# A change to a kernel

A Trainium2 kernel in raw Bass. Each change is traced through the code before it is run; then its result is given, and at the end why.

## The inputs

The reference program's inputs, by name, type and shape:

~~~text
x: float32 [128, 64, 128]
ctx_1024: float32 [128, 64, 128]
mask_Bx1x1xS2_if1: int32 [128, 1, 1, 64]
g_xattn: float32 [2]
g_ffn: float32 [2]
L0_xattn_Wq: float32 [128, 128]
L0_xattn_bq: float32 [128]
L0_xattn_Wk: float32 [128, 128]
L0_xattn_bk: float32 [128]
L0_xattn_Wv: float32 [128, 128]
L0_xattn_bv: float32 [128]
L0_xattn_Wo: float32 [128, 128]
L0_xattn_bo: float32 [128]
L0_ffn_router_w: float32 [8, 128]
L0_ffn_W1: float32 [8, 128, 512]
L0_ffn_b1: float32 [8, 512]
L0_ffn_W2: float32 [8, 512, 128]
L0_ffn_b2: float32 [8, 128]
L1_xattn_Wv: float32 [8, 8]
L1_xattn_Wk: float32 [8, 8]
L1_xattn_Wq: float32 [8, 8]
L1_xattn_Wo: float32 [128, 128]
L1_xattn_bo: float32 [128]
L1_ffn_gate_w: float32 [128, 4]
L1_ffn_gate_b: float32 [4]
L1_ffn_dp_w1: float32 [128, 64]
L1_ffn_dp_b1: float32 [64]
L1_ffn_dp_w2: float32 [64, 1]
L1_ffn_dp_b2: float32 [1]
L1_ffn_ew1: float32 [4, 128, 256]
L1_ffn_eb1: float32 [4, 256]
L1_ffn_ew2: float32 [4, 256, 128]
L1_ffn_eb2: float32 [4, 128]
~~~

## The kernel

This version passes the check below. Parts that the changes do not touch are left out, as marked.

~~~python
import numpy as np
import concourse.bass as bass
from concourse import mybir
from contextlib import ExitStack
F32 = mybir.dt.float32
F32R = mybir.dt.float32r
BF16 = mybir.dt.bfloat16
I32 = mybir.dt.int32
ALU = mybir.AluOpType
ACT = mybir.ActivationFunctionType
AX = mybir.AxisListType.X
P = 128
B, S, DM = 128, 64, 128
H, DK = 16, 8
TOK = B * S
TILES = TOK // P
GROUPS = TILES // 2
GT = 2 * P
VW = 2 * DK + 2
# ... lines 20 to 25 left out
ET = 256
NT = 2 * TOK // ET + E0
# ... lines 28 to 55 left out
def at(u, k, mult=1, add=0, per=2):
    if isinstance(u, int):
        return mult * (per * u + k) + add
    return u * (per * mult) + (mult * k + add)
# ... lines 60 to 68 left out
def carry(touch, value):
    if not isinstance(value, int):
        touch()
class Group:
    def __init__(self, u, k, layer):
        self.u, self.k, self.layer, self.par = u, k, layer, k % 2
    def plus(self, d):
        return Group(self.u, self.k + d, self.layer)
    def real(self):
        return not isinstance(self.u, int) or 0 <= self.k < GROUPS
    def at(self, mult=1, add=0):
        return at(self.u, self.k, mult, add, STEPS)
    def count(self, mult=1, add=0):
        return at(self.u, self.k, mult, add + mult * GROUPS * self.layer, STEPS)
    def half_count(self):
        return self.u * (8 * STEPS) + 16 * (self.k // 2 + 1 + GROUPS // 2 * self.layer)
# ... lines 85 to 98 left out
def ln_step(g):
    return at(g.u, g.k, 1, 3 + g.layer * (GROUPS + 4), STEPS)
def wait(eng, sem, value):
    if not isinstance(value, int) or value > 0:
        eng.wait_ge(sem, value)
def build(nc, A, out):
    with ExitStack() as ctx:
        def sb(name, shape, dt=F32):
            return ctx.enter_context(nc.sbuf_tensor(name, shape, dt))
        def sem(name):
            return ctx.enter_context(nc.semaphore(name))
        ps_s = ctx.enter_context(nc.psum_tensor("ps_s", [P, 4, 512], F32))
        ps_p = ctx.enter_context(nc.psum_tensor("ps_p", [P, 2, 512], F32))
        ps_m = ctx.enter_context(nc.psum_tensor("ps_m", [P, 2, 512], F32))
        x = sb("x", [P, TILES, DM])
        xn3T = sb("xn3T", [P, TOK])
        cst = sb("cst", [P, C_ALL])
        tri = sb("tri", [P, P], BF16)
        ones = sb("ones", [P, P], BF16)
        ind = sb("ind", [P, P], BF16)
        negm = sb("negm", [P, TILES, S], BF16)
        neg_id = sb("neg_id", [P, P], F32R)
        mrow = [sb(f"mrow{i}", [P, 2, S], BF16) for i in range(2)]
        mxh = [sb(f"mxh{i}", [P, 2, 8], F32R) for i in range(2)]
        mxl = [sb(f"mxl{i}", [P, 2, 8], F32R) for i in range(2)]
        wq = [sb(f"wq{i}", [P, DM]) for i in range(2)]
        wk = [sb(f"wk{i}", [P, DM]) for i in range(2)]
        wv = [sb(f"wv{i}", [P, DM]) for i in range(2)]
        wo = [sb(f"wo{i}", [P, DM]) for i in range(2)]
        bcol = sb("bcol", [P, 3])
        bo = [sb(f"bo{i}", [P, DM]) for i in range(2)]
        orow = [sb(f"orow{i}", [P, DM]) for i in range(2)]
# ... lines 131 to 143 left out
        c2 = sb("c2", [P, E1, DM])
        ctxg = [sb(f"ctxg{i}", [P, 4, 2, S]) for i in range(2)]
        xn = [sb(f"xn{i}", [P, 2, DM]) for i in range(2)]
        xnT = [sb(f"xnT{i}", [P, GT]) for i in range(2)]
        qT = [sb(f"qT{i}", [P, GT]) for i in range(2)]
        bkm = sb("bkm", [P, 4])
        Kbd = [sb(f"Kbd{i}", [P, 4, 4, S]) for i in range(2)]
        Vbd = [sb(f"Vbd{i}", [P, 4, 8, VW]) for i in range(2)]
        Pr = [sb(f"Pr{i}", [P, 4, 512]) for i in range(2)]
        mx = [sb(f"mx{i}", [P, 4, 8]) for i in range(2)]
        PT = [sb(f"PT{i}", [P, 512]) for i in range(4)]
        rden = sb("rden", [P, 2, 8, 2])
        On = [sb(f"On{i}", [P, 2, DM]) for i in range(2)]
        OT = [sb(f"OT{i}", [P, GT]) for i in range(2)]
        xc = [sb(f"xc{i}", [P, 2, DM]) for i in range(2)]
        xn2 = [sb(f"xn2{i}", [P, 2, DM]) for i in range(2)]
        xn2T = [sb(f"xn2T{i}", [P, GT]) for i in range(2)]
# ... lines 161 to 191 left out
        moved = Pr[1][:, 0, 0:2 * TILES].rearrange("p (s n) -> p s n", s=2)
        cge = Pr[0][:, 2, 0:E0 * TOK // ET].rearrange("p (e n) -> p e n", e=E0)
        tge, tjump = (Pr[0][0:1, i, 0:NT * (E0 - 1)].rearrange("p (n e) -> p n e", e=E0 - 1) for i in range(2))
        tef = sb("tef", [1, NT])
        trf = sb("trf", [1, NT])
        last = sb("last", [1, 1])
        tei = sb("tei", [1, NT], I32)
        tri_row = sb("tri_row", [1, NT], I32)
# ... lines 200 to 207 left out
        def late(col, n):
            return xn3T[:, col:col + n]
# ... lines 210 to 214 left out
        b2s = [late(EX + 6 * ET + DM * i, DM) for i in range(4)]
        EX += 6 * ET + 4 * DM + 2 * F0
        b2a = late(EX, E0 * DM)
        d_all = late(EX + E0 * DM, TILES * E0).rearrange("p (t e) -> p t e", e=E0)
        xn2r = late(0, 2 * STEPS * DM).rearrange("p (s t d) -> p s t d", s=STEPS, t=2)
        assert 2 * STEPS * DM + TILES * S <= EX and EX + E0 * DM + TILES * E0 <= TOK
        mask_in = late(2 * STEPS * DM, TILES * S)
        maskn = mask_in.bitcast(I32).rearrange("p (t k) -> p t k", t=TILES)
        b1s = [sb(f"b1s{i}", [P, FB0]) for i in range(4)]
        ysb = [w1a[:, 2 * GT * i:2 * GT * (i + 1)].rearrange("p (s t d) -> p s t d", s=2, t=2) for i in range(2)]
        gi = [sb(f"gi{i}", [P, 4], I32) for i in range(2)]
        t1 = sb("t1", [P, 2, HD1])
        t2 = sb("t2", [P, 2, HD1])
        z_all = sb("z_all", [P, TILES])
        gl = sb("gl", [P, TILES, E1])
        big = [Pr[i][:, 0:2, :].rearrange("p a (t e f) -> p (a t) e f", e=E1, f=E1) for i in range(2)]
        sel = Pr[0][:, 2, 0:TILES * E1].rearrange("p (t e) -> p t e", e=E1)
        we = sb("we", [P, TILES, E1])
        ent, ent2, gmx, kt = (sb(n, [P, TILES]) for n in ("ent", "ent2", "gmx", "kt"))
        hD = [Kbd[i][:, :, :, :].rearrange("p a b k -> p (a b k)").rearrange("p (f t) -> p f t", f=FB1)
# ... lines 235 to 240 stand in the diff
        blk = cst[:, C_BLK:C_BLK + 4]
        desc = cst[:, C_DESC:C_DESC + E0]
        base = cst[:, C_BASE:C_BASE + E0]
        bank6, bank7 = ps_m[:, 0, :], ps_m[:, 1, :]
        lg_bank, kq_bank, rk_bank, v_bank = (ps_s[:, i, :] for i in range(4))
        ones_ready, arrays_in = sem("ones_ready"), sem("arrays_in")
# ... lines 247 to 252 stand in the diff
            "tanh_done", "consts_done", "wo_scaled", "bv_done", "orow_done"))
        lnq_st, lnq_mv, xn_ready = (sem(n) for n in ("lnq_st", "lnq_mv", "xn_ready"))
        lnf_st, lnf_mv, xn2_ready = (sem(n) for n in ("lnf_st", "lnf_mv", "xn2_ready"))
        ln_ve, ln_rs = sem("ln_ve"), sem("ln_rs")
        xt_done, kq_done, v_done, s_done, pt_done, pv_done = (sem(n) for n in (
            "xt_done", "kq_done", "v_done", "s_done", "pt_done", "pv_done"))
        ot_done, out_done, xt2_done, lg_done, rk_done = (sem(n) for n in (
            "ot_done", "out_done", "xt2_done", "lg_done", "rk_done"))
        xnT_ready, kq_ready, v_ready = (sem(n) for n in ("xnT_ready", "kq_ready", "v_ready"))
        max_done, sub_done, exp_done, pt_ready = (sem(n) for n in ("max_done", "sub_done", "exp_done", "pt_ready"))
        high_done, low_done, less_done = (sem(n) for n in ("high_done", "low_done", "less_done"))
        rec_done, on_ready, ot_ready, xc_ready, x1_ready = (sem(n) for n in (
            "rec_done", "on_ready", "ot_ready", "xc_ready", "x1_ready"))
        xn2T_ready, lg_read, gate_step = (sem(n) for n in ("xn2T_ready", "lg_read", "gate_step"))
        route, hot_ready, rank_read, seen_ready, pos_ready = (sem(n) for n in (
            "route", "hot_ready", "rank_read", "seen_ready", "pos_ready"))
        scattered = [sem(f"scattered{i}") for i in range(STEPS)]
        place2, place_ready, move_step = sem("place2"), sem("place_ready"), sem("move_step")
        cnt_done, cnti_ready, plan_step, plan_ready, zeros_in = (sem(n) for n in (
            "cnt_done", "cnti_ready", "plan_step", "plan_ready", "zeros_in"))
        dexp_done, w_step, w_ready = (sem(n) for n in ("dexp_done", "w_step", "w_ready"))
        rows_in = [sem(f"rows_in{i}") for i in range(4)]
        rows_out = [sem("rows_out0"), sem("rows_out1")]
        w1_ready, w2_ready, xinT_ready, yo_ready = (sem(n) for n in ("w1_ready", "w2_ready", "xinT_ready", "yo_ready"))
        b2_ready = sem("b2_ready")
        et_done, h_done, gelu_done, y_done = (sem(n) for n in ("et_done", "h_done", "gelu_done", "y_done"))
        gathered = [sem("gathered0"), sem("gathered1")]
        gi_ready, comb_step, comb_done = (sem(n) for n in ("gi_ready", "comb_step", "comb_done"))
        ent_step, ent_act, gates_step, gates_act, gates_ready = (sem(n) for n in (
            "ent_step", "ent_act", "gates_step", "gates_act", "gates_ready"))
        xinTh_ready, w1l_ready = sem("xinTh_ready"), sem("w1l_ready")
        v_in = sem("v_in")
        v1_split, x_split, order_step = sem("v1_split"), sem("x_split"), sem("order_step")
        h1_done, relu_done, y1_done, acc_b, acc_y, out_st = (sem(n) for n in (
# ... lines 287 to 297 left out
        def bank_free(pe, bank, g, name):
            names = jobs(bank, g)
            i = [n for n, _ in names].index(name)
# ... lines 301 to 308 left out
        def scores_read(pe, g, q):
            last = g if g.real() else Group(0, GROUPS - 1, g.layer)
# ... lines 311 to 314 left out
        def steps(eng, layer, step):
            for s in range(-4, GROUPS + 4):
                step(Group(0, s, layer))
        def router_due(g, off, at_once=None):
# ... lines 319 to 321 left out
            for end, start in SPREAD.items():
                if g.k == start - 3 - off:
                    return Group(0, end, g.layer)
            for end, start in AT_ONCE.items():
                if at_once is not None and g.k == start + at_once:
                    return Group(0, end, g.layer)
            return None
        def sl(t, n=1):
            return slice(t, t + n) if isinstance(t, int) else bass.ds(t, n)
        block = ctx.enter_context(nc.Block())
# ... lines 332 to 342 stand in the diff
                        rows = slice(DK * h, DK * h + DK)
                        sp.dma_start(Kbd[g.par][rows, :, h % 4, :],
                                     A["ctxT"][rows, tokens].rearrange("p (b i k) -> p b i k", b=4, i=2)[:, :, 0, :]
                                     ).then_inc(kbd_in[g.par], 16)
            xv = A["x"].rearrange("(t p) d -> p t d", p=P)
            sp.dma_start(x[:, 0:8, :], xv[:, 0:8, :]).then_inc(x_in0, 16)
            for dst, src in ((cst[:, :], A["consts"]), (wk[0][:, :], A["L0_xattn_Wk"]),
                             (wq[0][:, :], A["L0_xattn_Wq"]), (bcol[:, :], A["bcol"])):
                sp.dma_start(dst, src).then_inc(arrays_in, 16)
            load_ctx(Group(0, 0, 0))
            for dst, src in ((wv[0][:, :], A["L0_xattn_Wv"]), (gates[:, :], A["gates"].partition_broadcast(P)),
                             (wo[0][:, :], A["L0_xattn_Wo"]),
                             (bo[0][:, :], A["L0_xattn_bo"].partition_broadcast(P))):
                sp.dma_start(dst, src).then_inc(setup_in, 16)
            load_ctx(Group(0, 1, 0))
            sp.dma_start(x[:, 8:TILES, :], xv[:, 8:TILES, :]).then_inc(x_in1, 16)
            sp.wait_ge(mask_clear, 1)
            for r in range(4):
                sp.dma_start(maskn[32 * r:32 * r + 2, :, :],
                             A["mask"].rearrange("(t b) k -> b t k", b=2)).then_inc(late_in, 16)
            for dst, src in ((wr0[:, :], A["wr0"]),
                             (bo[1][:, :], A["L1_xattn_bo"].partition_broadcast(P)), (wo[1][:, :], A["wo1"]),
                             (wq[1][:, :], A["wq1"]), (wk[1][:, :], A["wk1"]), (wv[1][:, :], A["wv1"]),
                             (wr1[:, :], A["wr1"]),
                             (gb1[:, :], A["L1_ffn_gate_b"].partition_broadcast(P)),
                             (db1[:, :], A["L1_ffn_dp_b1"].partition_broadcast(P)),
                             (dw2[:, :], A["dw2"].partition_broadcast(P)),
                             (db2[:, :], A["L1_ffn_dp_b2"].partition_broadcast(P))):
                sp.dma_start(dst, src).then_inc(late_in, 16)
            def step(g):
                if g.plus(2).real() and (g.layer or g.k >= 0):
                    load_ctx(g.plus(2))
                if g.layer == 0 and g.k == 3:
                    for dst, src in ((b1a[:, :], A["b1a"]),
                                     (b2a, A["b2a"].partition_broadcast(P)),
                                     (c1[:, :], A["c1"]),
                                     (c2[:, :, :].rearrange("p e d -> p (e d)"), A["c2"].partition_broadcast(P))):
                        sp.dma_start(dst, src).then_inc(experts_in, 16)
                if g.layer == 0 and 4 <= g.k < 4 + E0:
                    e = g.k - 4
                    sp.dma_start(w1a[:, F0 * e:F0 * e + F0], A["L0_ffn_W1"][e, :, :]).then_inc(experts_in, 16)
                    sp.dma_start(w2a[:, F0 * e:F0 * e + F0].rearrange("p (f d) -> p f d", f=FB0),
                                 A["L0_ffn_W2"][e, :, :].rearrange("(f p) d -> p f d", p=P)).then_inc(experts_in, 16)
            steps(sp, 0, step)
            sp.wait_ge(cnti_ready, 1)
            for e in range(E0):
                n = sp.value_load(cnti[0:1, e:e + 1], min_val=0, max_val=TOK)
                sp.dma_start(lists[bass.ds(n + e * RE, ET), :].rearrange("(p b) d -> p (b d)", p=P),
                             zero[:, :]).then_inc(zeros_in, 16)
            sp.wait_ge(zeros_in, 16 * E0)
            sp.wait_ge(plan_ready, 1)
            for slot in scattered:
                sp.wait_ge(slot, 64 * GROUPS // STEPS)
            def load_rows(u, k):
                wait(sp, et_done, at(u, k, 1, -3, 4))
                r = sp.value_load(tri_row[0:1, sl(at(u, k, per=4))], min_val=0, max_val=E0 * RE - ET)
                sp.dma_start(xin[k % 4], lists[bass.ds(r, ET), :].rearrange("(t p) d -> p t d", p=P)).then_inc(
                    rows_in[k % 4], 16)
            def store_rows(u, k):
# ... lines 402 to 415 stand in the diff
            for dst, src in ((v1.rearrange("p (e f) -> p e f", e=E1), A["L1_ffn_ew1"].rearrange("e d f -> d e f")),
                             (v2.rearrange("p (e f d) -> p (e f) d", e=E1, f=FB1),
                              A["L1_ffn_ew2"].rearrange("e (f p) d -> p (e f) d", p=P))):
                sp.dma_start(dst, src).then_inc(v_in, 16)
            sp.wait_ge(wo_scaled, 2)
            steps(sp, 1, step)
            ov = out.rearrange("(t p) d -> p t d", p=P)
            def store_out(c):
                sp.wait_ge(acc_y, c * (4 * E1) + 4 * E1)
                sp.dma_start(ov[:, sl(c * 4, 4), :], x[:, sl(c * 4, 4), :]).then_inc(out_st, 16)
            with sp.Fori(0, TILES // 4) as c:
                store_out(c)
            sp.wait_ge(out_st, 16 * (TILES // 4))
        @block.gpsimd
        def _(pool):
# ... lines 431 to 440 left out
            def rows_plus_constant(g):
                if g.layer == 0:
# ... lines 443 to 450 left out
                nc.gpsimd.tensor_tensor(xc[g.par][:, :, :], x[:, sl(g.at(2), 2), :],
                                        orow[g.layer][:, :].unsqueeze(1).to_broadcast([P, 2, DM]),
                                        ALU.add).then_inc(xc_ready, 1)
            def scatter(g, slots):
                pool.wait_ge(pos_ready, g.block(1))
                pool.wait_ge(xn2_ready, g.count(2, 2))
                carry(lambda: touch(g.par), g.at())
# ... lines 458 to 467 left out
            def split(src, high, low, out_sem, number, spot=0):
                n = src.shape[1]
                none = zero[:, :].unsqueeze(1).to_broadcast([P, n // ET, ET])
# ... lines 471 to 473 left out
                carry(lambda: touch(spot), number)
                nc.gpsimd.tensor_tensor(low, src, high.bitcast(F32), ALU.subtract).then_inc(out_sem, 1)
            def split_chunk(u, k):
# ... lines 477 to 479 left out
                else:
                    pool.wait_ge(xn2T_ready, GROUPS + 2 * k + 2)
                split(xn3T[:, sl(at(u, k, CH), CH)], xh[k], xl[k], x_split, at(u, k, 2, 1), 2 + k)
# ... lines 483 to 488 left out
            def gather(g):
                i = g.par
                wait(pool, comb_done, g.at(2, -2))
                carry(lambda: touch(2), g.at())
# ... lines 493 to 495 left out
                carry(lambda: touch(3), g.at())
# ... lines 497 to 502 left out
            def step(g):
# ... lines 504 to 509 left out
                if g.layer == 0:
# ... lines 511 to 530 left out
            with pool.Fori(0, NT // 4 - 1) as u:
                for k in range(4):
                    low_weights(u, k + 2)
            for k in range(NT - 4, NT - 2):
                low_weights(0, k + 2)
            pool.wait_ge(rows_out[0], 16 * (NT // 2))
            pool.wait_ge(rows_out[1], 16 * (NT // 2))
            pool.wait_ge(place_ready, 1)
            pool.wait_ge(orow_done, 2)
            steps(pool, 1, step)
            pool.wait_ge(xn2T_ready, 2 * GROUPS)
            with pool.Fori(1, TOK // CH // 2) as u:
# ... lines 543 to 545 left out
        def _(act):
            def copy(dst, src, bias=None):
                if bias is None:
                    return nc.scalar.activation(dst, src, ACT.Copy)
                return nc.scalar.activation(dst, src, ACT.Identity, bias=bias)
            def heads_out(g):
                act.wait_ge(ot_done, g.count(1, 1))
                wait(act, out_done, g.count(1, -1))
                copy(OT[g.par][:, :], bank6[:, 0:GT]).then_inc(ot_ready, 1)
            def tokens_in(g):
                act.wait_ge(xt_done, g.count(1, 1))
                wait(act, kq_done, g.count(1, -1))
                copy(xnT[g.par][:, :], bank7[:, 0:GT]).then_inc(xnT_ready, 1)
            def probs_out(g, c):
                act.wait_ge(pt_done, g.count(4, c + 1))
                wait(act, pv_done, g.count(4, c - 3))
                copy(PT[c][:, :], ps_p[:, c % 2, :]).then_inc(pt_ready, 1)
            def exps(g, q):
                if q < 2:
                    act.wait_ge(sub_done, g.count(2, q + 1))
                    src = Pr[g.par][:, q, :]
                else:
                    act.wait_ge(less_done, g.count(2, q - 1))
                    wait(act, pt_done, g.count(4, -4))
                    src = ps_s[:, q, :]
                nc.scalar.activation(Pr[g.par][:, q, :], src, ACT.Exp,
                                     scale=SCALES[g.layer]).then_inc(exp_done, 1)
            def keys_queries(g):
                act.wait_ge(kq_done, g.count(1, 1))
                wait(act, s_done, g.count(4, -4))
                if g.layer == 0:
                    copy(qT[g.par][:, :], kq_bank[:, GT:2 * GT], bcol[:, 0:1])
                    for i in range(4):
                        ins = nc.scalar.activation(Kbd[g.par][:, :, i, :], kq_bank[:, 0:GT].rearrange("p (b k) -> p b k", b=4),
                                                   ACT.Identity, bias=bkm[:, i:i + 1], scale=blk[:, i:i + 1])
                    ins.then_inc(kq_ready, 1)
# ... lines 582 to 589 stand in the diff
                    c = slice(DK * i, DK * i + DK)
                    ins = copy(Vbd[g.par][r, :, :, c], v[r, :, :, :])
                ins.then_inc(v_ready, 1)
            def tokens2(g):
                act.wait_ge(xt2_done, g.count(1, 1))
                wait(act, lg_done, g.count(1, -1))
                if g.layer == 1:
                    copy(xn3T[:, sl(g.at(GT), GT)], bank7[:, 0:GT])
                copy(xn2T[g.par][:, :], bank7[:, 0:GT]).then_inc(xn2T_ready, 1)
            def relu(u, k):
                wait(act, y1_done, u * 4 + (k - 1))
                for f in range(FB1):
                    act.wait_ge(h1_done, u * 8 + (2 * k + f + 1))
                    nc.scalar.activation(hD[k % 2][:, f, :], ps_s[:, (2 * k + f + 1) % 4, :], ACT.Relu,
                                         bias=c1[:, (k % 4) * FB1 + f:(k % 4) * FB1 + f + 1]).then_inc(relu_done, 1)
            def step(g):
                def have(d):
                    return g.plus(d).real()
                def now(work, d, *more):
                    if have(d):
                        work(g.plus(d), *more)
# ... lines 611 to 617 left out
                if g.layer == 0:
# ... lines 619 to 625 left out
                if g.layer == 0:
                    now(keys_queries, 1)
                    now(values, 1)
# ... lines 629 to 631 left out
                else:
                    now(values, 1)
                    now(keys_queries, 1)
                    if g.k == GROUPS + 1:
# ... lines 636 to 643 left out
            def high_rows(u, k):
                act.wait_ge(et_done, at(u, k, 1, 1, 4))
                wait(act, h_done, at(u, k, 2, -2, 4))
                copy(xinTh[k % 2], ps_p[:, k % 2, 0:ET]).then_inc(xinTh_ready, 1)
            def gelu(u, k):
# ... lines 649 to 651 left out
                for f in range(FB0):
                    if f % 2 == 0:
                        act.wait_ge(h_done, at(u, k, 2, 1 + f // 2, 4))
                    nc.scalar.activation(hT[i][:, f, :], ps_s[:, 2 * i + f // 2, ET * (f % 2):ET * (f % 2 + 1)],
                                         ACT.Gelu_apprx_tanh, bias=b1s[k % 4][:, f:f + 1]).then_inc(gelu_done, 1)
            high_rows(0, 0)
            for k in range(4):
                high_rows(0, k + 1)
                gelu(0, k)
            with act.Fori(1, NT // 4 - 1) as u:
                for k in range(4):
                    high_rows(u, k + 1)
                    gelu(u, k)
            for k in range(NT - 4, NT):
# ... lines 666 to 673 stand in the diff
            nc.scalar.activation(ent2[:, :], ent2[:, :], ACT.Exp, scale=-1.0).then_inc(ent_act, 1)
            act.wait_ge(gates_step, 2)
            nc.scalar.activation(we[:, :, :], we[:, :, :], ACT.Exp).then_inc(gates_act, 1)
            act.wait_ge(ent_act, 1)
            nc.scalar.activation(ent2[:, :], ent2[:, :], ACT.Ln, bias=1.0).then_inc(ent_act, 1)
            for k in range(2, E1):
                relu(0, k)
            with act.Fori(1, TILES // 4) as u:
# ... lines 682 to 684 left out
        def _(dve):
# ... lines 686 to 690 left out
            def statistics(g, slot, s_st):
                carry(lambda: touch(slot), g.at())
                for j in range(2):
                    V.bn_stats(st[:, slot + j, :], flat(x[:, sl(g.at(2, j)), :])).then_inc(s_st, 1)
            def moments(g, slot, s_st, s_mv, s_out):
                dve.wait_ge(s_st, g.count(2, 2))
                wait(dve, s_out, g.count(2, 0))
                carry(lambda: touch(slot + 1), g.at())
# ... lines 699 to 705 left out
            def statistics_in(g):
                if g.layer == 0:
# ... lines 708 to 720 left out
            def normalise_mid(g, step_):
                if g.layer == 0:
                    wait(dve, scattered[g.k % STEPS], g.slot_count(1))
                    normalise(g, 0, xn2r[:, g.k % STEPS, :, :], step_, xn2_ready)
                else:
                    wait(dve, xt2_done, g.count(1, -1))
                    normalise(g, 0, xn2[g.par], step_, xn2_ready)
            def residual(g):
                dve.wait_ge(out_done, g.count(1, 1))
                dve.wait_ge(xc_ready, g.count(1, 1))
                V.tensor_tensor(x[:, sl(g.at(2), 2), :], bank6[:, 0:GT].rearrange("p (t d) -> p t d", t=2),
                                xc[g.par][:, :, :], ALU.add).then_inc(x1_ready, 1)
            def per_key(ap):
                return ap.rearrange("p (h k) -> p h k", k=S)
            def maximum(g, q):
                dve.wait_ge(s_done, g.count(4, ORDER.index(q) + 1))
                V.tensor_reduce(mx[g.par][:, q, :], per_key(ps_s[:, q, :]), AX, ALU.max).then_inc(max_done, 1)
            def subtract(g, q):
                dve.wait_ge(max_done, g.count(4, ORDER.index(q) + 1))
                wait(dve, pv_done, g.count(4, -4))
                V.tensor_tensor(per_key(Pr[g.par][:, q, :]), per_key(ps_s[:, q, :]),
                                mx[g.par][:, q, :].unsqueeze(2).to_broadcast([P, 8, S]),
# ... lines 743 to 751 left out
            def heads_view(pr):
                return (bank7, bank6)[pr][:, 0:8 * VW].rearrange("p (j c) -> p j c", j=8)
# ... lines 754 to 757 left out
            def heads(g, pr):
                dve.wait_ge(rec_done, g.count(2, pr + 1))
                wait(dve, ot_done, g.count(1, -1))
                V.tensor_tensor(On[g.par][:, pr, :].rearrange("p (j h d) -> p j h d", j=8, h=2),
                                heads_view(pr)[:, :, 0:2 * DK].rearrange("p j (h d) -> p j h d", h=2),
                                rden[:, pr, :, :].unsqueeze(3).to_broadcast([P, 8, 2, DK]), ALU.mult).then_inc(on_ready, 1)
# ... lines 764 to 769 left out
            def chain(sem_, start):
                n = [0]
                def link(ins):
                    n[0] += 1
                    ins.then_inc(sem_, 1)
                    dve.wait_ge(sem_, start + n[0])
                return link
            def ranked(m):
                return desc.unsqueeze(1).to_broadcast([P, m, E0])
            def per_tile(ap, m):
                return ap[:, 0:m].unsqueeze(2).to_broadcast([P, m, E0])
# ... lines 781 to 801 left out
            def both_choices(g):
                link = chain(route, g.block(0) * ROUTE + 10)
                m, _ = g.block_tiles()
# ... lines 805 to 809 left out
            def route_places(g):
                m, tile0 = g.block_tiles()
                dve.wait_ge(rk_done, g.block(1))
                V.tensor_tensor(rank[:, 0:m, :], rk_bank[:, 0:m * E0].rearrange("p (t e) -> p t e", t=m),
                                base.unsqueeze(1).to_broadcast([P, m, E0]), ALU.add).then_inc(rank_read, 1)
# ... lines 815 to 817 left out
                V.tensor_tensor(rsel[:, :, 0:m, :], hot[:, :, 0:m, :],
                                rank[:, 0:m, :].unsqueeze(1).to_broadcast([P, 2, m, E0]), ALU.mult).then_inc(route, 1)
# ... lines 820 to 832 left out
            def gate_logits(g):
                lg = lg_bank[:, 0:2 * (E1 + HD1)].rearrange("p (t e) -> p t e", t=2)
                dve.wait_ge(lg_done, g.count(1, 1))
                V.tensor_tensor(gl[:, sl(g.at(2), 2), :], lg[:, :, 0:E1],
                                gb1[:, :].unsqueeze(1).to_broadcast([P, 2, E1]), ALU.add)
                V.tensor_tensor(t1[:, :, :], lg[:, :, E1:], db1[:, :].unsqueeze(1).to_broadcast([P, 2, HD1]),
                                ALU.add).then_inc(lg_read, 1)
            def gate_hidden(g):
                dve.wait_ge(lg_read, g.count(1, 1))
                V.scalar_tensor_tensor(t2[:, :, :], t1[:, :, :], 0.0, dw2[:, :].unsqueeze(1).to_broadcast([P, 2, HD1]),
# ... lines 843 to 869 left out
            def step(g):
                def have(d):
                    return g.plus(d).real()
                def now(work, d, *more):
                    if have(d):
                        work(g.plus(d), *more)
# ... lines 876 to 917 left out
                else:
# ... lines 919 to 941 left out
                    if g.k == GROUPS + 1:
                        dve.wait_ge(pt_done, LAST.count(4, 4))
                        dve.wait_ge(gate_step, GROUPS)
# ... lines 945 to 951 left out
            def out_weights():
                dve.wait_ge(setup_in, SETUP)
                dve.wait_ge(tanh_done, 1)
                V.tensor_scalar(wo[0][:, :], wo[0][:, :], tg[:, 0:1], None, ALU.mult).then_inc(wo_scaled, 1)
# ... lines 956 to 959 left out
            def layer1_constants():
                dve.wait_ge(late_in, LATE)
                V.tensor_scalar(negm[:, :, :], maskn, 0, NEG, ALU.is_equal, ALU.mult)
                V.tensor_scalar(wo[1][:, :], wo[1][:, :], tg[:, 1:2], None, ALU.mult).then_inc(wo_scaled, 1)
                V.tensor_scalar(orow[1][:, :], bo[1][:, :], tg[:, 1:2], None, ALU.mult).then_inc(orow_done, 1)
            V.memset(ones[:, :], 1.0).then_inc(ones_ready, 1)
# ... lines 966 to 1008 left out
            V.tensor_copy(place[:, :, :], place[:, :, :]).then_inc(place_ready, 1)
# ... lines 1010 to 1020 left out
            def stage_w1(u, k, e):
# ... lines 1022 to 1025 left out
                wait(dve, yo_ready, at(u, k, 1, -3, 4))
                V.tensor_copy(b2s[k % 4], b2a[:, bass.ds(e * DM, DM)]).then_inc(b2_ready, 1)
# ... lines 1028 to 1030 left out
            def rows_turned(u, k):
                dve.wait_ge(xinTh_ready, at(u, k, 1, 1, 4))
                V.tensor_tensor(xinTl[k % 2], ps_p[:, k % 2, 0:ET], xinTh[k % 2].bitcast(F32), ALU.subtract).then_inc(xinT_ready, 1)
            def rows_made(u, k):
# ... lines 1035 to 1037 left out
                wait(dve, rows_out[i], u * 32 + 16 * (k // 2))
                V.tensor_tensor(yo[i], ps_m[:, i, 0:ET].rearrange("p (t d) -> p t d", t=2),
                                b2s[k % 4].unsqueeze(1).to_broadcast([P, 2, DM]), ALU.add).then_inc(yo_ready, 1)
# ... lines 1041 to 1054 left out
            with dve.Fori(1, NT // 4 - 1) as u:
                for k in range(4):
                    tile_step(u, k)
            for k in range(NT - 4, NT - 1):
                tile_step(0, k)
            tile_step(0, NT - 1, more=False)
            tile_step(0, NT, more=False)
            dve.wait_ge(folded_done, 1)
            V.tensor_copy(wq[1][:, :], bank6[:, 0:DM]).then_inc(folded_ready, 1)
            steps(dve, 1, step)
            link = chain(ent_step, 0)
            dve.wait_ge(gate_step, 2 * GROUPS)
# ... lines 1067 to 1069 left out
            def be(ap):
                return ap.unsqueeze(2).to_broadcast([P, TILES, E1])
# ... lines 1072 to 1089 left out
            def add_expert(u, e):
# ... lines 1091 to 1096 left out
                for t in range(4):
                    tile = flat(x[:, sl(u * 4 + t), :])
                    dve.wait_ge(acc_b, u * 16 + (4 * e + t + 1))
                    V.scalar_tensor_tensor(tile, y_banks[e][:, DM * t:DM * (t + 1)], flat(we[:, sl(u * 4 + t), e:e + 1]), tile,
                                           ALU.mult, ALU.add).then_inc(acc_y, 1)
            with dve.Fori(0, TILES // 4) as u:
# ... lines 1103 to 1105 left out
        def _(pe):
            mm, turn = nc.tensor.matmul, nc.tensor.transpose
            def heads_turned(g):
                bank_free(pe, 6, g.plus(2), "OT")
                pe.wait_ge(on_ready, g.count(2, 2))
                for t in range(2):
                    ins = turn(bank6[:, P * t:P * t + P], On[g.par][:, t, :], ident)
                ins.then_inc(ot_done, 1)
            def scores(g):
# ... lines 1115 to 1117 left out
                ranks_before = router_due(g, -5, 1) if g.layer == 0 else None
# ... lines 1119 to 1122 left out
                if g.layer == 1:
                    pe.wait_ge(kbd_in[g.par], g.u * (8 * (H + 1) * STEPS) + 16 * (H + 1) * (g.k // 2 + 1))
                    carry(lambda: mm(ps_s[:, 2, 0:1], ones[:, :], ones[:, 0:1], start=True, stop=True,
                                     skip_group_check=True), g.at())
                    for q in ORDER:
                        rows = slice(32 * q, 32 * q + 2)
                        mm(ps_s[:, q, :].rearrange("p (t h k) -> p t h k", t=2, h=4), ind[rows, :],
                           mrow[g.par][rows, :, :].unsqueeze(2).to_broadcast([2, 2, 4, S]),
                           start=True, stop=False, skip_group_check=True)
                for b in range(4):
                    for q in ORDER:
                        rows = slice(32 * q, 32 * q + 32)
                        ins = mm(ps_s[S * (b % 2):S * (b % 2) + S, q, GT * (b // 2):GT * (b // 2) + GT],
                                 qT[g.par][rows, S * b:S * b + S], Kbd[g.par][rows, b, :, :].rearrange("p h k -> p (h k)"),
                                 start=(g.layer == 0 and b < 2), stop=True, skip_group_check=True)
                        if b == 3:
                            ins.then_inc(s_done, 1)
            def less_maximum(g, q):
                pe.wait_ge(low_done, g.count(1, 1))
                for part_ in (mxh, mxl):
                    ins = mm(ps_s[:, q, :].rearrange("p (h k) -> p h k", k=S), neg_id[:, :],
                             part_[g.par][:, q - 2, :].unsqueeze(2).to_broadcast([P, 8, S]),
                             start=False, stop=True, skip_group_check=True)
                ins.then_inc(less_done, 1)
            def tokens_turned(g):
                bank_free(pe, 7, g.plus(-1), "XT")
                pe.wait_ge(xn_ready, g.count(2, 2))
                for t in range(2):
                    ins = turn(bank7[:, P * t:P * t + P], xn[g.par][:, t, :], ident)
                ins.then_inc(xt_done, 1)
            def project_out(g):
                bank_free(pe, 6, g.plus(2), "OUT")
                pe.wait_ge(ot_ready, g.count(1, 1))
                for t in range(2):
                    ins = mm(bank6[:, P * t:P * t + P], OT[g.par][:, P * t:P * t + P], wo[g.layer][:, :], start=True, stop=True)
                ins.then_inc(out_done, 1)
            def probs_turned(g, c):
                pr, half = c // 2, c % 2
                pe.wait_ge(exp_done, g.count(4, 4 - 2 * half))
                wait(pe, pt_ready, g.count(4, c - 1))
                for i in range(4):
                    j = 4 * half + i
                    col = GT * pr + P * (j % 2)
                    ins = turn(ps_p[:, c % 2, P * i:P * i + P], Pr[g.par][:, j // 2, col:col + P], ident)
                ins.then_inc(pt_done, 1)
            def probs_by_values(g, c):
# ... lines 1169 to 1171 left out
                pe.wait_ge(pt_ready, g.count(4, c + 1))
                pe.wait_ge(v_ready, g.count(1, 1))
                for i in range(4):
                    j = 4 * half + i
                    for b in range(2):
                        ins = mm((bank7, bank6)[pr][S * b:S * b + S, VW * j:VW * (j + 1)],
                                 PT[c][:, P * i + S * b:P * i + S * b + S], Vbd[g.par][:, 2 * pr + b, j, :],
                                 start=True, stop=True)
                ins.then_inc(pv_done, 1)
            def keys_queries(g):
                wait(pe, sub_done, g.count(2, 0))
                if g.layer == 0:
                    pe.wait_ge(ctx_in[g.par], g.half_count())
                    mm(kq_bank[:, 0:GT], wk[0][:, :], ctxg[g.par][:, :, 0, :], start=True, stop=True)
                pe.wait_ge(xnT_ready, g.count(1, 1))
                mm(kq_bank[:, GT:2 * GT], wq[g.layer][:, :], xnT[g.par][:, :], start=True, stop=True).then_inc(kq_done, 1)
# ... lines 1188 to 1199 stand in the diff
                rows = xn2r[:, g.k % STEPS, :, :] if g.layer == 0 else xn2[g.par]
                for t in range(2):
                    ins = turn(bank7[:, P * t:P * t + P], rows[:, t, :], ident)
                ins.then_inc(xt2_done, 1)
            def logits(g):
                scores_read(pe, g.plus(3), 0)
                pe.wait_ge(xn2T_ready, g.count(1, 1))
                w = (wr0, wr1)[g.layer]
                n = w.shape[1]
                for t in range(2):
                    ins = mm(lg_bank[:, n * t:n * t + n], xn2T[g.par][:, P * t:P * t + P], w[:, :], start=True, stop=True)
                ins.then_inc(lg_done, 1)
            def ranks(g, step_):
                m, _ = g.block_tiles()
# ... lines 1214 to 1217 left out
                mm(o, tri[:, :], hotb[:, 0:m, :], start=True, stop=False, skip_group_check=True)
                for i in range(1, m):
                    mm(o[:, i:, :], ones[:, :], hotb[:, 0:m - i, :], start=False, stop=False, skip_group_check=True)
                mm(o, ones[:, :], seenb[:, :].unsqueeze(1).to_broadcast([P, m, E0]), start=False, stop=True,
                   skip_group_check=True).then_inc(rk_done, 1)
            def warm(n):
                for _ in range(n):
                    mm(ps_p[:, 1, :].rearrange("p (r c) -> p r c", r=4), ones[:, :],
                       ones[:, :].unsqueeze(1).to_broadcast([P, 4, P]), start=True, stop=True)
# ... lines 1227 to 1238 stand in the diff
                    pe.wait_ge(x_split, u * 4 + (2 * c + 2))
                for f in parts:
                    n = 2 * k + f
                    wait(pe, relu_done, u * (4 * E1) + (n - 3))
                    w = slice(F1 * e + P * f, F1 * e + P * f + P)
                    mm(ps_s[:, (n + 1) % 4, :], v1h[:, w], xh[c % 2], start=True, stop=False)
                    mm(ps_s[:, (n + 1) % 4, :], v1h[:, w], xl[c % 2], start=False, stop=False)
                    mm(ps_s[:, (n + 1) % 4, :], v1l[:, w], xh[c % 2], start=False, stop=True).then_inc(h1_done, 1)
            def rows1(u, k):
# ... lines 1248 to 1250 left out
                for t in range(4):
                    for f in range(FB1):
                        c = (e * FB1 + f) * P
                        ins = mm(y_banks[k % 4][:, P * t:P * t + P], hD[k % 2][:, f, P * t:P * t + P], v2[:, c:c + P],
                                 start=(f == 0), stop=(f == FB1 - 1))
                ins.then_inc(y1_done, 1)
            def step(g):
                def now(work, d, *more):
                    if g.plus(d).real():
                        work(g.plus(d), *more)
                if g.layer == 0 and g.k == 3:
                    pe.wait_ge(late_in, LATE)
                if g.layer == 0 and g.k == 1:
                    pe.wait_ge(orow_done, 1)
                if g.layer == 0:
# ... lines 1266 to 1281 left out
                    now(logits, -3)
                    if g.k == -1:
                        pe.wait_ge(consts_done, 1)
                        pe.wait_ge(setup_in, SETUP)
                    now(values, 1)
                    if g.k == 0:
                        bias_row()
                    block = router_due(g, -4, 0)
# ... lines 1290 to 1296 stand in the diff
                    now(probs_turned, -1, 1)
                    now(heads_turned, -2)
                    now(tokens2_turned, -3)
                    now(project_out, -2)
                    now(probs_turned, -1, 2)
                    now(probs_by_values, -1, 0)
                    now(probs_turned, -1, 3)
                    now(probs_by_values, -1, 1)
                    now(less_maximum, 0, 2)
# ... lines 1306 to 1312 stand in the diff
            def experts_first(g):
                if g.k == GROUPS:
                    pe.wait_ge(v1_split, 2)
                    pe.wait_ge(v_in, 16 * 2)
                    pe.wait_ge(exp_done, LAST.count(4, 4))
                    pe.wait_ge(sub_done, LAST.count(2, 2))
                    hidden1(0, 0)
                if g.k == GROUPS + 1:
                    pe.wait_ge(pt_ready, LAST.count(4, 4))
# ... lines 1322 to 1324 left out
            warm(10)
# ... lines 1326 to 1328 left out
            mm(bank6[:, 0:E0], ones[:, :], seenb[:, :], start=True, stop=True).then_inc(cnt_done, 1)
            pe.wait_ge(pos_ready, BLOCKS)
            warm(40)
            def rows_turned(u, k):
# ... lines 1333 to 1335 left out
                for t in range(2):
                    ins = turn(ps_p[:, i, P * t:P * t + P], xin[k % 4][:, t, :], ident)
                ins.then_inc(et_done, 1)
            def hidden(u, k):
# ... lines 1340 to 1343 left out
                for f in range(FB0):
                    o = ps_s[:, 2 * i + f // 2, ET * (f % 2):ET * (f % 2 + 1)]
                    w = slice(P * f, P * f + P)
                    mm(o, w1h[i][:, w], xinTh[i], start=True, stop=False, skip_group_check=True)
                    mm(o, w1h[i][:, w], xinTl[i], start=False, stop=False, skip_group_check=True)
                    ins = mm(o, w1l[i][:, w], xinTh[i], start=False, stop=True, skip_group_check=True)
                    if f % 2:
                        ins.then_inc(h_done, 1)
            def rows_made(u, k):
# ... lines 1353 to 1355 left out
                wait(pe, yo_ready, at(u, k, 1, -1, 4))
                for t in range(2):
                    for f in range(FB0):
                        ins = mm(ps_m[:, i, P * t:P * t + P], hT[i][:, f, P * t:P * t + P], w2s[i][:, P * f:P * f + P],
                                 start=(f == 0), stop=(f == FB0 - 1))
                ins.then_inc(y_done, 1)
            def tile_step(u, k):
                pe_first = isinstance(u, int)
                if not pe_first or k + 1 < NT:
                    rows_turned(u, k + 1)
                if not pe_first or 0 <= k < NT:
                    hidden(u, k)
                if not pe_first or k >= 1:
                    rows_made(u, k - 1)
            pe.wait_ge(cnti_ready, 1)
            pe.wait_ge(xn2T_ready, GROUPS)
            for k in range(-1, 4):
                tile_step(0, k)
            with pe.Fori(1, NT // 4 - 1) as u:
                for k in range(4):
# ... lines 1376 to 1388 stand in the diff
            pe.wait_ge(x1_ready, 2 * GROUPS)
            hidden1(0, 1, (1,))
            for k in range(2, 2 * E1 + 1):
                hidden1(0, k)
                rows1(0, k - 1)
            with pe.Fori(1, TOK // CH // 2 - 1) as u:
                for k in range(1, 2 * E1 + 1):
                    hidden1(u, k)
# ... lines 1397 to 1401 left out
def kernel(**inputs):
# ... lines 1403 to 1405 left out
    def blocks(w):
        d = np.zeros((DM, DM), np.float32)
# ... lines 1408 to 1413 left out
    arrays |= {
        "x": f["x"].reshape(TOK, DM),
        "ctxT": np.broadcast_to(f["ctx_1024"].transpose(2, 0, 1)[:, :, None, :], (DM, B, 2, S)).reshape(DM, 2 * TOK),
        "mask": f["mask_Bx1x1xS2_if1"].reshape(B, S),
# ... lines 1418 to 1432 left out
    ins = {n: nc.dram_tensor(f"in_{n}", v.shape, mybir.dt.from_np(v.dtype), kind="ExternalInput").ap()
           for n, v in arrays.items()}
    out = nc.dram_tensor("out", (TOK, DM), F32, kind="ExternalOutput").ap()
    build(nc, ins, out)
    r = run_bass_kernel_spmd(nc, [{f"in_{n}": v for n, v in arrays.items()}], core_ids=[0])
    return r.results[0]["out"].reshape(B, S, DM)
~~~

## The check

Each version is built for the chip and then run in the instruction-level simulator with its race detector on. The run must end, and the outputs must be finite and agree with the reference within bounds. A version can fail by a data race, a semaphore race, a deadlock, NaN or inf, wrong values, a read of memory that it has not written, or a refusal by the build. The simulator fills memory that was never written with NaN and refuses most reads of bytes that still belong to an earlier tile.

## Change 1, to the kernel above

~~~diff
--- before.py
+++ after.py
@@ -235,6 +235,11 @@
               for i in range(2)]
         y_banks = [ps_p[:, 0, :], ps_p[:, 1, :], ps_m[:, 0, :], ps_m[:, 1, :]]
         LAST = Group(0, GROUPS - 1, 1)
+        homes = ([Pr[i][:, n // 2, GT * (n % 2):GT * (n % 2) + GT] for i in range(2) for n in range(8)]
+                 + [PT[n // 2][:, GT * (n % 2):GT * (n % 2) + GT] for n in range(8)]
+                 + [ctxg[i][:, 2 * n:2 * n + 2, :, :].rearrange("p b i k -> p (b i k)") for i in range(2) for n in range(2)]
+                 + [t[i][:, :, :].rearrange("p t d -> p (t d)") for t in (xn2, On) for i in range(2)])
+        V_ORDER = [*range(8), *range(9, GROUPS // 2), 8]
         lists = nc.dram_tensor("lists", [E0 * RE, DM], F32, kind="Internal").ap()
         louts = nc.dram_tensor("louts", [NT * ET, DM], F32, kind="Internal").ap()
         ident = cst[:, C_ID:C_ID + P]
@@ -247,6 +252,8 @@
         setup_in, late_in, x_in0, x_in1, experts_in = (sem(n) for n in (
             "setup_in", "late_in", "x_in0", "x_in1", "experts_in"))
         ctx_in = [sem("ctx_in0"), sem("ctx_in1")]
+        late_ctx = [sem(f"late_ctx{i}") for i in range(4)]
+        v1_done, v1_kept = sem("v1_done"), sem("v1_kept")
         kbd_in = [sem("kbd_in0"), sem("kbd_in1")]
         folded_done, folded_ready, mask_clear = sem("folded_done"), sem("folded_ready"), sem("mask_clear")
         tanh_done, consts_done, wo_scaled, bv_done, orow_done = (sem(n) for n in (
@@ -332,11 +339,12 @@
         @block.sync
         def _(sp):
             def load_ctx(g):
-                wait(sp, v_done, g.count(1, -1))
                 tokens = sl(g.at(2 * GT), 2 * GT)
-                sp.dma_start(ctxg[g.par][:, :, :, :].rearrange("p b i k -> p (b i k)"),
-                             A["ctxT"][:, tokens]).then_inc(ctx_in[g.par], 16)
-                if g.layer == 1:
+                if g.layer == 0:
+                    wait(sp, v_done, g.count(1, -1))
+                    sp.dma_start(ctxg[g.par][:, :, :, :].rearrange("p b i k -> p (b i k)"),
+                                 A["ctxT"][:, tokens]).then_inc(ctx_in[g.par], 16)
+                else:
                     sp.wait_ge(s_done, g.count(4, -4))
                     sp.dma_start(mrow[g.par][:, :, :], negm[:, sl(g.at(2), 2), :]).then_inc(kbd_in[g.par], 16)
                     for h in range(H):
@@ -402,14 +410,20 @@
                 sp.wait_ge(yo_ready, at(u, k, 1, 1, 4))
                 sp.dma_start(louts[sl(at(u, k, ET, 0, 4), ET), :].rearrange("(t p) d -> p t d", p=P),
                              yo[k % 2]).then_inc(rows_out[k % 2], 16)
-            for k in range(8):
+            def load_late_ctx(n):
+                if n >= 4:
+                    sp.wait_ge(late_ctx[n % 4], 16 * (n // 4))
+                sp.dma_start(homes[n].rearrange("p (b k) -> p b k", b=4),
+                             A["ctxT"][:, 2 * GT * n:2 * GT * n + 2 * GT].rearrange("p (b i k) -> p b i k", b=4, i=2)[:, :, 0, :]
+                             ).then_inc(late_ctx[n % 4], 16)
+            for k in range(NT):
                 load_rows(0, k)
                 if k >= 6:
                     store_rows(0, k - 6)
-            with sp.Fori(2, NT // 4) as u:
-                for k in range(4):
-                    load_rows(u, k)
-                    store_rows(u, k - 6)
+                if k == 6:
+                    sp.wait_ge(place_ready, 1)
+                if k % 2 == 0 and 0 <= k // 2 - 3 < GROUPS:
+                    load_late_ctx(k // 2 - 3)
             for k in range(NT - 6, NT):
                 store_rows(0, k)
             sp.wait_ge(yo_ready, NT)
@@ -582,8 +596,13 @@
                 else:
                     copy(qT[g.par][:, :], kq_bank[:, GT:2 * GT]).then_inc(kq_ready, 1)
             def values(g):
-                act.wait_ge(v_done, g.count(1, 1))
-                v = v_bank[:, 0:GT].rearrange("p (b j d) -> p b j d", b=4, j=8)
+                if g.layer == 0:
+                    act.wait_ge(v_done, g.count(1, 1))
+                    v = v_bank[:, 0:GT]
+                else:
+                    act.wait_ge(v1_kept, V_ORDER.index(g.k // 2) + 1)
+                    v = xn3T[:, GT * g.k:GT * g.k + GT]
+                v = v.rearrange("p (b j d) -> p b j d", b=4, j=8)
                 wait(act, pv_done, g.count(4, -4))
                 for i in range(2):
                     r = slice(S * i, S * i + S)
@@ -666,8 +685,14 @@
                 if k + 1 < NT:
                     high_rows(0, k + 1)
                 gelu(0, k)
-            act.wait_ge(rows_out[0], 16 * (NT // 2))
-            act.wait_ge(rows_out[1], 16 * (NT // 2))
+            for i, n in enumerate(V_ORDER):
+                if n == 9:
+                    act.wait_ge(yo_ready, NT)
+                if n == 8:
+                    act.wait_ge(rows_out[0], 16 * (NT // 2))
+                    act.wait_ge(rows_out[1], 16 * (NT // 2))
+                act.wait_ge(v1_done, i + 1)
+                copy(xn3T[:, 2 * GT * n:2 * GT * n + 2 * GT], ps_s[:, i % 4, :]).then_inc(v1_kept, 1)
             steps(act, 1, step)
             relu(0, 1)
             act.wait_ge(ent_step, 2)
@@ -1188,12 +1213,23 @@
             def values(g):
                 wait(pe, exp_done, g.count(4, -2))
                 pe.wait_ge(ctx_in[g.par], g.half_count())
-                w = wv[g.layer][:, :].rearrange("p (j i d) -> p j i d", j=8, i=2)
+                w = wv[0][:, :].rearrange("p (j i d) -> p j i d", j=8, i=2)
                 for b in range(4):
                     for i in range(2):
                         ins = mm(v_bank[S * i:S * i + S, S * b:S * b + S].rearrange("p (j d) -> p j d", j=8),
                                  ctxg[g.par][:, b, 0, :], w[:, :, i, :], start=True, stop=True)
                 ins.then_inc(v_done, 1)
+            def late_values(i, n):
+                wait(pe, v1_kept, i - 3)
+                w = wv[1][:, :].rearrange("p (j i d) -> p j i d", j=8, i=2)
+                for k in (2 * n, 2 * n + 1):
+                    pe.wait_ge(late_ctx[k % 4], 16 * (k // 4 + 1))
+                    o = ps_s[:, i % 4, GT * (k % 2):GT * (k % 2) + GT]
+                    for b in range(4):
+                        for r in range(2):
+                            ins = mm(o[S * r:S * r + S, S * b:S * b + S].rearrange("p (j d) -> p j d", j=8),
+                                     homes[k][:, S * b:S * b + S], w[:, :, r, :], start=True, stop=True)
+                ins.then_inc(v1_done, 1)
             def tokens2_turned(g):
                 bank_free(pe, 7, g.plus(3), "XT2")
                 pe.wait_ge(xn2_ready, g.count(2, 2))
@@ -1227,12 +1263,6 @@
             def bias_row():
                 pe.wait_ge(wo_scaled, 1)
                 mm(bank6[:, 0:DM], bcol[:, 2:3].to_broadcast([P, P]), wo[0][:, :], start=True, stop=True).then_inc(bv_done, 1)
-            def keep_clock(g, c, n):
-                wait(pe, pt_ready, g.count(4, c - 1))
-                carry(lambda: mm(ps_p[:, c % 2, 0:1], ones[:, :], ones[:, 0:1], start=True, stop=True), g.at())
-                for _ in range(n):
-                    mm(ps_p[:, c % 2, :].rearrange("p (r c) -> p r c", r=4), ones[:, :],
-                       ones[:, :].unsqueeze(1).to_broadcast([P, 4, P]), start=True, stop=True)
             def hidden1(u, k, parts=range(FB1)):
                 e, c = k % E1, k // E1
                 if e == 0 and 0 in parts:
@@ -1290,7 +1320,6 @@
                     if block:
                         ranks(block, g)
                 else:
-                    now(keep_clock, -1, 0, 1)
                     now(probs_turned, -1, 0)
                     now(scores, 0)
                     now(tokens_turned, 1)
@@ -1306,7 +1335,6 @@
                     now(less_maximum, 0, 3)
                     now(probs_by_values, -1, 2)
                     now(logits, -3)
-                    now(values, 1)
                     now(probs_by_values, -1, 3)
                     now(keys_queries, 1)
                     experts_first(g)
@@ -1376,13 +1404,13 @@
                     tile_step(u, k)
             for k in range(NT - 4, NT + 1):
                 tile_step(0, k)
-            pe.wait_ge(yo_ready, NT)
-            pe.wait_ge(wo_scaled, 2)
-            mm(bank6[:, 0:DM], wq[1][:, :], wk[1][:, :], start=True, stop=True).then_inc(folded_done, 1)
+            for i, n in enumerate(V_ORDER):
+                late_values(i, n)
+                if i == 4:
+                    pe.wait_ge(yo_ready, NT)
+                    pe.wait_ge(wo_scaled, 2)
+                    mm(bank6[:, 0:DM], wq[1][:, :], wk[1][:, :], start=True, stop=True).then_inc(folded_done, 1)
             pe.wait_ge(folded_ready, 1)
-            pe.wait_ge(rows_out[0], 16 * (NT // 2))
-            pe.wait_ge(rows_out[1], 16 * (NT // 2))
-            warm(36)
             steps(pe, 1, step)
             pe.wait_ge(xn2T_ready, 2 * GROUPS)
             pe.wait_ge(lg_read, 2 * GROUPS)
~~~

### Trace

1. The diff, hunk by hunk.
- Names: `homes` gives 32 [P,256] areas in `Pr`, `PT`, `ctxg`, `xn2`, `On`. `V_ORDER` is 0..7, 9..15, 8.
- Semaphores: `late_ctx[0..3]`, `v1_done`, `v1_kept`.
- SP `load_ctx`: layer 1 no longer loads `ctxg` or waits on `v_done`.
- SP expert loop: fully unrolled, with a `place_ready` wait at k = 6 and `load_late_ctx`.
- ACT `values`: layer 1 reads `xn3T` after `v1_kept`.
- ACT tail: 16 copies from `ps_s` to `xn3T`; the `rows_out` waits move to n == 8.
- PE: `late_values` is new; `keep_clock`, layer-1 `values`, `warm(36)` and two `rows_out` waits go. The fold moves to i == 4.

2. Shapes. 16 pieces of `Pr`, 8 of `PT`, 4 of `ctxg`, 4 of `xn2`/`On` make 32 = GROUPS. A `ctxg` piece is 2·2·64 = 256 contiguous elements. The DMA source is 512 columns viewed as b=4, i=2, k=64 with i=0 taken, so 256 elements, matching `"p (b k) -> p b k"`. `homes[k][:, S*b:S*b+S]` is batch b's keys. Output `o[S*r.., S*b..]` has the old `v_bank` layout, at partitions 0 or 64. Operands sit in SBUF and output in PSUM. Each matmul's output stays in one bank.

3. Are all 32 contexts loaded? `k % 2 == 0 and 0 <= k // 2 - 3 < GROUPS` gives n=0 at k=6, n=17 at k=40 and n=31 at k=68. That needs NT > 68. NT = 64 + E0, and E0 is in left-out lines. NT is handled in fours. E0 = 8 gives NT = 72, where k=70 would give n=32 and the bound excludes it; `tge` then needs 72·7 = 504 of 512 columns. E0 = 4 would leave n=31 unloaded and PE hung. The upper bound has a purpose only for E0 > 4, so 8 is the likelier reading, though no printed line fixes it.

4. `late_ctx` counts. Load n=4 waits `late_ctx[0] >= 16`, n=31 waits `late_ctx[3] >= 112`. PE for k=0 waits 16, for k=17 waits 80 on `late_ctx[1]`, for k=31 waits 128 on `late_ctx[3]`. Only one DMA per semaphore is in flight, so each full 16 belongs to its transfer. This meets the Trainium skill's DMA page on two DMAs sharing one semaphore.

5. Do the homes still hold live data when written? Before any load, SP waits `plan_ready` and every `scattered`, so layer-0 attention up to group 31 has finished with `Pr`, `PT`, `On` and `ctxg`: the scatter follows `xn2_ready`, which follows residual, `out_done` and `pv_done`. `moved` lies in `Pr[1]` and `cge` in `Pr[0]`; the copy that raises `place_ready` precedes the expert loop on DVE, and SP waits for it at k=6 before n=0. Other aliases could stand in lines 161 to 191 or 200 to 214; those are not visible.

6. Can the `place_ready` wait hang? Its producer precedes `stage_w1` and the tile steps in DVE's stream. SP has by then issued loads 0..6 and store 0, and DVE's producer needs no later SP transfer in the printed lines. It is reached.

7. Unrolled SP loop. Load k waits `et_done` k-2, the store at k=6 is store 0, at k=40 store 34, at k=71 store 65; stores 66..71 follow. Order and counts equal the old Fori form. There are now 72 `value_load` calls instead of 8 plus a loop body. Whether the builder reuses registers for them is not shown; this stays a build risk.

8. PSUM entry to `late_values`. i=0 writes bank 0, i=3 bank 3, with no wait. Expert `hidden` used these banks and ACT's gelu read them. The last `rows_made` multiplies `hT` of tile NT-1, which is ACT's final gelu output; its exact wait is in lines 1353 to 1355. ACT being FIFO, earlier gelus are finished. For i=4 the wait is `v1_kept >= 1`, so copy 0 has left bank 0; i=9 waits 6 (copy 5, bank 1); i=15 waits 12 (copy 11, bank 3). Exact.

9. `xn3T` overwrites. Copies 0..7 cover columns 0..4095, after `v1_done`, which PE raises after its last expert matmul; PE reads of weights and rows there are over. Copies 9..15 cover 4608..8191, where `b2s` and `b2a` may lie, read by DVE until the last `yo` add: `act.wait_ge(yo_ready, NT)` comes first. Copy 8 covers 4096..4607 and waits both `rows_out` totals, as suits `yo`, which DMAs read. Is `yo` there? With FB0 = 4, the EX increment is 1536+512+1024 = 3072. EX starting at 3072 with four `xin` pieces first puts `yo` at exactly 4096. The defining lines are left out, but the split agrees with that.

10. The fold at i=4: bank 6 was read by DVE for `yo`; `yo_ready >= NT` closes it. DVE raises `folded_ready` after its tiles, and PE waits before layer 1. ACT's added wait at n=9 is for DVE tiles, the one at n=8 for SP stores; neither of these two needs PE's later work. No cycle.

11. Layer-1 `values` on ACT. Group 0 waits `v1_kept >= 1`; group 16 and 17 wait 16; group 18 waits `index(9)+1 = 9`; group 31 waits 15. Index i+1 is the copy of n, and columns `GT*g.k` fall in `2*GT*n`. The later `tokens2(g)` writes the same columns, but its input depends on `pv_done(g)`, hence on `v_ready(g)`, so the read is over. Pool's splits wait on `xn2T_ready`.

12. Do homes get overwritten before `late_values` reads them? In layer 1, `Pr`, `PT`, `On` and `xn2` are written only downstream of `s_done`, `pt_done`, `pv_done` or `out_done` of layer 1, which PE raises after all `late_values`. DVE may enter layer 1 early, after i=4, but its first work is on `x`, statistics and `xn`, not on a home.

13. First layer-1 writes of `ps_s`. `keys_queries` waits `xnT_ready`, which ACT produces after all 16 copies; the Trainium skill's PSUM page calls ScalarE strict FIFO, so bank 1 is free. Scores need the ACT-produced inputs too.

14. Removed PE `values` took its `exp_done` wait with it. Bank 3 in `scores(g)` must follow the reads of group g-1. `now(probs_turned, -1, 0)` comes before `scores` and waits `exp_done >= count(4,4)` of g-1, so all four quarters are read; `keep_clock`'s own wait is repeated in `probs_turned`. `v_done` stops at layer 0's total, and its printed layer-1 waiters are gone. `rows_out` on PE guarded no PE access; ACT and Pool hold their own waits.

15. Weighing. No printed line yields a fault. Open are E0, the aliases in hidden lines, and registers for 72 loads. The riskiest new access is ACT writing `xn3T` over expert buffers, closed by `v1_done`, `yo_ready >= NT` and the `rows_out` waits before n=8. A pass is forecast.

Verdict before the run: it passes the check (chance of passing: 77 in 100).

### Result

The version passed the check. It also gave the right result on a Trainium2 chip.

## Why change 1 passed

A near version failed with a data race:

~~~text
PsumBankConflict: PSUM bank conflict (core 0): Activation READ(ps_s) and the earlier PE WRITE(ps_s) both use PSUM bank 0, partitions 0-31, and nothing orders them: the earlier instruction is PE instruction #4541 and engine Activation is only synchronized with PE instructions through #4534.
Prior Instruction I-16923 :  PE Matmult out=[dt.float32@ps_s_set+448:[[2048, 64], [1, 64]]] in=[dt.float32@wv1_set:[[128, 128], [16, 8], [1, 8]], dt.float32@Pr0_set+448:[[2048, 128], [1, 64]]] start_tensor_calc=True stop_tensor_calc=True tile_size=(128, 64) tile_position=(0, 0) 
[cut]
~~~

From that version to this one (the hunks that bear on the fault; 2 others are left out):

~~~diff
--- before.py
+++ after.py
@@ -240,5 +240,5 @@
                  + [ctxg[i][:, 2 * n:2 * n + 2, :, :].rearrange("p b i k -> p (b i k)") for i in range(2) for n in range(2)]
                  + [t[i][:, :, :].rearrange("p t d -> p (t d)") for t in (xn2, On) for i in range(2)])
-        V_ORDER = [*range(16), *range(18, GROUPS), 16, 17]
+        V_ORDER = [*range(8), *range(9, GROUPS // 2), 8]
         lists = nc.dram_tensor("lists", [E0 * RE, DM], F32, kind="Internal").ap()
         louts = nc.dram_tensor("louts", [NT * ET, DM], F32, kind="Internal").ap()
@@ -687,11 +687,11 @@
                 gelu(0, k)
             for i, n in enumerate(V_ORDER):
-                if n == 18:
+                if n == 9:
                     act.wait_ge(yo_ready, NT)
-                if n == 16:
+                if n == 8:
                     act.wait_ge(rows_out[0], 16 * (NT // 2))
                     act.wait_ge(rows_out[1], 16 * (NT // 2))
                 act.wait_ge(v1_done, i + 1)
-                copy(xn3T[:, GT * n:GT * n + GT], ps_s[:, i // 2 % 4, GT * (i % 2):GT * (i % 2) + GT]).then_inc(v1_kept, 1)
+                copy(xn3T[:, 2 * GT * n:2 * GT * n + 2 * GT], ps_s[:, i % 4, :]).then_inc(v1_kept, 1)
             steps(act, 1, step)
             relu(0, 1)
@@ -1221,12 +1221,13 @@
                 ins.then_inc(v_done, 1)
             def late_values(i, n):
-                wait(pe, v1_kept, i - 7)
-                pe.wait_ge(late_ctx[n % 4], 16 * (n // 4 + 1))
+                wait(pe, v1_kept, i - 3)
                 w = wv[1][:, :].rearrange("p (j i d) -> p j i d", j=8, i=2)
-                o = ps_s[:, i // 2 % 4, GT * (i % 2):GT * (i % 2) + GT]
-                for b in range(4):
-                    for r in range(2):
-                        ins = mm(o[S * r:S * r + S, S * b:S * b + S].rearrange("p (j d) -> p j d", j=8),
-                                 homes[n][:, S * b:S * b + S], w[:, :, r, :], start=True, stop=True)
+                for k in (2 * n, 2 * n + 1):
+                    pe.wait_ge(late_ctx[k % 4], 16 * (k // 4 + 1))
+                    o = ps_s[:, i % 4, GT * (k % 2):GT * (k % 2) + GT]
+                    for b in range(4):
+                        for r in range(2):
+                            ins = mm(o[S * r:S * r + S, S * b:S * b + S].rearrange("p (j d) -> p j d", j=8),
+                                     homes[k][:, S * b:S * b + S], w[:, :, r, :], start=True, stop=True)
                 ins.then_inc(v1_done, 1)
             def tokens2_turned(g):
~~~

The easiest place to break is the handover of `ps_s` from PE to ACT. `late_values(i, n)` fills both 256-column halves of bank `i % 4`, from `homes[2n]` and `homes[2n+1]`, and raises `v1_done` once, after the second half. ACT waits `i + 1` and reads the whole bank with `ps_s[:, i % 4, :]`. PE returns to that bank only after `wait(pe, v1_kept, i - 3)`: at i = 4 it needs copy 0, at i = 15 copy 11. While ACT reads one bank, PE can write only the other three.

The near version signalled per half. Its `v1_done` reached 1 after columns 0 to 255 of bank 0. ACT then read them while PE, at i = 1, wrote columns 256 to 511 of the same bank; `i - 7` held nothing back. The message names that write: `ps_s_set+448` from `Pr0_set+448` is `homes[1]`, b = 3, r = 0. With eight matmuls per call, #4534 ends i = 0 and #4541 is the seventh of i = 1.

The deciding rule is in the message and the Trainium skill's page on PSUM: two engines on one bank and quadrant must be ordered, even at disjoint columns. That page measured the error on trn2. The near version on a chip: not run.

The trace in hindsight. The forecast was right. Step 8 decided it: its reuse counts (1, 6 and 12) recount exactly. It tested only PE's return to a bank; it never asked whether ACT's read could meet PE's write of the other half, which the single `v1_done` per bank closes. Step 7 is false at "Load k waits `et_done` k-2": `at(u, k, 1, -3, 4)` with u = 0 gives k-3. Step 3 (E0), step 5 (other aliases), step 8 (the final `hT` wait) and step 9 (where `yo` and `b2s` lie) rested on left-out lines or a guess. The pass settles that all 32 loads are issued and that the build accepts the unrolled `value_load` calls.

To carry over. When PE results are handed to ACT in pieces smaller than a PSUM bank, check that the done count rises only after PE's last write to that bank and quadrant, and that PE's next write there waits for the reader.
